# A change to a kernel

A Trainium2 kernel in raw Bass for eight cores. Each change is traced through the code before it is run; then its result is given, and at the end why.

## The inputs

From the reference program:

~~~python
kernel_name = 'mk_hybrid_d1_jaxref_r8_e373a1'
~~~

The reference program's inputs, by name, type and shape, before any split over the cores:

~~~text
L0_attn_a_x: float32 [2, 1024, 128]
L0_attn_a_W_q: float32 [128, 1024]
L0_attn_a_W_k: float32 [128, 1024]
L0_attn_a_W_v: float32 [128, 1024]
L0_attn_a_content_bias: float32 [16, 64]
L0_attn_a_relative_bias: float32 [16, 64]
L0_attn_a_W_rel: float32 [64, 64]
L0_attn_a_b_rel: float32 [64]
L0_attn_a_W_o: float32 [1024, 128]
L0_attn_a_b_o: float32 [128]
L0_attn_b_w_qkv: float32 [128, 384]
L0_attn_b_b_qkv: float32 [384]
L0_attn_b_w_out: float32 [128, 128]
L0_attn_b_b_out: float32 [128]
L0_ffn_W_r: float32 [128, 128]
L0_ffn_W_k: float32 [128, 128]
L0_ffn_W_v: float32 [128, 128]
L0_ffn_mu_r: float32 [128]
L0_ffn_mu_k: float32 [128]
~~~

## The kernel

This version passes the check below. Parts that the changes do not touch are left out, as marked.

~~~python
from contextlib import ExitStack
import numpy as np
import concourse.bass as bass
from concourse import mybir
P = 128
E = 128
NB, NT = 2, 1024
CORES = 8
QUARTERS = CORES // NB
OWN = NT // QUARTERS
NQ = OWN + 1
BLK = NT // P
H, D = 16, 64
NP_ = H // 2
# ... lines 15 to 24 left out
HH = H // HALVES
# ... lines 26 to 37 left out
UNIT_SLOTS = [(0, 4), (3, 2), (0, 3)]
KEY_BLOCKS = [1, 2, 3, 4, 5, 0, 6, 7]
KEY_POS = [(0, 3), (3, 2), (5, 3)]
KEY_SLOTS = [(0, 3), (3, 2), (0, 3)]
# ... lines 42 to 51 left out
QSEL = 3
# ... lines 53 to 65 left out
REST = [("bo", E), ("bout", E), ("wr_t", E), ("wk_t", E), ("wv2_t", E), ("mu", 2), ("wqkv", 3 * E), ("wq_swap", E),
        ("bkv", 2 * E), ("bq", 2), ("rot_cos", BLK * DB), ("rot_sin", BLK * DB), ("wout", NP_ * E),
        ("cos_q", NQ), ("sin_q", NQ), ("keep", BLK), ("has_prev", 1), ("in_quad", QUADS)]
# ... lines 69 to 89 left out
def layouts(i):
# ... lines 91 to 100 left out
    whole = {
# ... lines 102 to 110 left out
        "wout": w_out,
# ... lines 112 to 117 left out
    for core in range(CORES):
# ... lines 119 to 122 left out
        at = order[FIRST_Q:FIRST_Q + NQ]
# ... lines 124 to 133 left out
def need(eng, semaphore, n):
    if n > 0:
        eng.wait_ge(semaphore, n)
def program(nc, ins, out_dram, xn_dram, rel_dram, rotated_dram):
    ctx = ExitStack()
    with ctx:
# ... lines 140 to 143 left out
        def sems(text):
            return [sem(name) for name in text.split()]
        ps = ctx.enter_context(nc.psum_tensor("ps", [P, 8, 512], F32))
# ... lines 147 to 156 left out
        R = {n: rest_in[:, s] for n, s in rest_at.items()}
        wout = R["wout"].rearrange("p (g e) -> p g e", e=E)
# ... lines 159 to 175 left out
        xw = sb("xw", [P, NC * NW * E + 2 * (NQ - OWN) * NP_])
        xwin = xw[:, 0:NC * NW * E].rearrange("p (c w e) -> p c w e", c=NC, w=NW)
        qt = sb("qt", [P, 2, CH])
        kt = sb("kt", [P, 2, 2, CK])
# ... lines 180 to 182 left out
        arena = sb("arena", [P, 2 * 2 * BLK * NQ])
# ... lines 184 to 200 left out
        kbuf = sb("kbuf", [P, 2 * SLOTS * E + NT])
        kf, kneg = (kbuf[:, k * SLOTS * E:(k + 1) * SLOTS * E].rearrange("p (k e) -> p k e", e=E) for k in range(2))
        kT = kbuf[:, 2 * SLOTS * E:]
        g_rel = kbuf[:, 0:RELW]
        c_rel = kbuf[:, RELW:2 * RELW]
        cd_rel = kbuf[0:D, 2 * RELW:3 * RELW]
        relkey = kbuf[:, 3 * RELW:3 * RELW + 2 * DELTAS]
        late = sb("late", [P, 2 * SLOTS * E + 2 * BLK * E])
        k_turn = late[:, 0:2 * SLOTS * E].rearrange("p (a t) -> p a t", a=2)
        rk = late[:, 2 * SLOTS * E:2 * SLOTS * E + BLK * E].rearrange("p (k e) -> p k e", e=E)
        v_tok = late[:, 2 * SLOTS * E + BLK * E:].rearrange("p (k e) -> p k e", e=E)
        mq = xw[:, 0:QUADS * NQ].rearrange("p (i t) -> p i t", t=NQ)
        rqx = xw[:, QUADS * NQ:QUADS * NQ + NP_ * NQ].rearrange("p (g t) -> p g t", g=NP_)
        rm_flat = rm[:].rearrange("p k a w h -> p (k a w h)")
        EARLY_POS = KEY_POS[0][1]
        LATE_POS = BLK - EARLY_POS
        r_early = rm_flat[:, 0:EARLY_SLOTS * ROWG * NQ].rearrange("p (k h t) -> p k h t", k=EARLY_SLOTS, h=ROWG)
        r_late = arena[:, 0:LATE_SLOTS * ROWG * NQ].rearrange("p (k h t) -> p k h t", k=LATE_SLOTS, h=ROWG)
        FEATS = ROWG * DB * DB
        pt_flat = pt[:].rearrange("p g t -> p (g t)")
        wf_of = lambda v, n: v.rearrange("p (h k a d) -> p h k a d", h=ROWG, k=n, a=DB)
        wf_early = [wf_of(pt_flat[:, i * EARLY_POS * FEATS:(i + 1) * EARLY_POS * FEATS], EARLY_POS) for i in range(QUADS - 1)]
        after_early = (QUADS - 1) * EARLY_POS * FEATS
        after_ring = LATE_SLOTS * ROWG * NQ
        wf_late = [wf_of(pt_flat[:, after_early:after_early + LATE_POS * FEATS], LATE_POS)]
        wf_late += [wf_of(arena[:, after_ring + i * LATE_POS * FEATS:after_ring + (i + 1) * LATE_POS * FEATS], LATE_POS) for i in range(QUADS - 2)]
        wf_late += [wf_of(wvo[:].rearrange("p h e -> p (h e)"), BLK)]
        z_early = band[:, 0:(NP_ // 2) * NQ].rearrange("p (g t) -> p g t", t=NQ)
        sm_flat, pr_flat = (t[:].rearrange("p a k h w -> p (a k h w)") for t in (sm, pr))
        q_neg = sm_flat[:, 0:2 * NQ].rearrange("p (a t) -> p a t", a=2)
        q_rot = sm_flat[:, 2 * NQ:3 * NQ]
        q_elu = pr_flat[:, 0:2 * NQ].rearrange("p (a t) -> p a t", a=2)
        qt_flat = qt[:].rearrange("p a t -> p (a t)")
# ... lines 234 to 242 stand in the diff
        kt_bufs = [kt[:, b] for b in range(2)] + [late[:, b * 2 * CK:(b + 1) * 2 * CK].rearrange("p (a t) -> p a t", a=2) for b in range(2)]
        qt_bufs = [qt[:, b] for b in range(2)] + [late[:, 4 * CK:4 * CK + CH], fx[:].rearrange("p k t -> p (k t)")[:, BLK * (1 + P) - CH:]]
        x_loaded = [sem(f"x_loaded{half}") for half in range(2)]
        wq_t_loaded = [sem(f"wq_t_loaded{half}") for half in range(2)]
        ident_loaded, fold_loaded, band_loaded, mask_loaded, value_loaded, rest_loaded = sems(
            "ident_loaded fold_loaded band_loaded mask_loaded value_loaded rest_loaded")
        kt_cleared = sem("kt_cleared")
        cleared, weights_ready, residual_ready = sems("cleared weights_ready residual_ready")
        idle_zeroed = sem("idle_zeroed")
        st0, mv0, lnv0, rstd0, xt_ps, xt_ev, xt_halo = sems("st0 mv0 lnv0 rstd0 xt_ps xt_ev xt_halo")
        xn0 = [sem(f"xn0_{half}") for half in range(2)]
        guard_stored, xn_stored = sems("guard_stored xn_stored")
        win_in = [sem(f"win_in{c}") for c in range(NC)]
        relkey_ps, relkey_ev, cd_ready, g_ps, g_ev, c_ps, c_ev, r_ps, r_ev = sems(
            "relkey_ps relkey_ev cd_ready g_ps g_ev c_ps c_ev r_ps r_ev")
        REL_PARTS = [(0, 0, 2), (0, 2, 4), (1, 0, 4)]
        rel_stored = [sem(f"rel_stored{g}") for g in range(len(REL_PARTS))]
        rm_in = [sem(f"rm_in{g}") for g in range(len(REL_PARTS))]
        rel_stored_late = sem("rel_stored_late")
        rm_in_late = [sem(f"rm_in_late{half}") for half in range(HALVES)]
        rm_dve, rm_pool = sems("rm_dve rm_pool")
        wvo_ps, wvo_ev = sems("wvo_ps wvo_ev")
        (q_ps, q_ev, k_ps, k_ev, s_ps, s_added, mx_done, sub_done, exp_done, sum_done, rec_done, norm_done, pt_ps, pt_ev,
         pv_ps, ze_ev, zo_ev, y_ps, x1_done) = sems(
            "q_ps q_ev k_ps k_ev s_ps s_added mx_done sub_done exp_done sum_done rec_done norm_done pt_ps pt_ev "
            "pv_ps ze_ev zo_ev y_ps x1_done")
        (f_st, f_mv, f_ln, f_rstd, f_xh, f_tps, f_tev, f_prevd, f_mixd, f_kps, f_rps, f_relu, f_sq, f_abs, f_exp, f_l1, f_ls, f_sig,
         f_vps, f_gate, f_out, f_back) = sems(
            "f_st f_mv f_ln f_rstd f_xh f_tps f_tev f_prevd f_mixd f_kps f_rps f_relu f_sq f_abs f_exp f_l1 f_ls f_sig f_vps f_gate f_out "
            "f_back")
        (b_st, b_mv, b_ln, b_rstd, b_xh, b_tps, b_tev, b_kps, b_vps, b_k, b_min, b_v, b_exp, b_elu, b_kt, b_t2, b_rot,
         key_kept) = sems(
# ... lines 275 to 282 stand in the diff
        flat = lambda v: v.rearrange("p k e -> p (k e)")
        blocks = lambda v: v.rearrange("p (k e) -> p k e", e=E)
        def unit_rows(u):
            first, n = UNITS[u]
            slot, whole = UNIT_SLOTS[u]
            return first, n, slice(slot + whole - n, slot + whole), slice(first * P, (first + n) * P)
        def unit_blocks(u):
            first, n = UNITS[u]
            return [0, 6, 7] if u == 2 else list(range(first, first + n))
        def unit_all(u):
            slot, n = UNIT_SLOTS[u]
            return n, slice(slot, slot + n)
        def key_rows(u):
            pos, n = KEY_POS[u]
            slot = KEY_SLOTS[u][0]
            return pos, n, slice(slot, slot + n)
        GATE_BANK, KEY_BANK, MID_BANK = (3, 0, 0), (4, 3, 3), (3, 3, 3)
        K_BANK, V_BANK = ((4, 0), (0, 0), (0, 0)), ((3, 0), (0, 2), (3, 0))
        def part(bank, k, n):
            return ps[:, bank, k * P:(k + n) * P]
        def gate_bank(u, k, n):
            return part(GATE_BANK[u], k, n)
        def key_bank(u, k, n):
            return part(KEY_BANK[u], k, n)
        def mid_bank(u, k, n):
            return part(MID_BANK[u], k, n)
        def k_bank(u, k, n):
            return part(K_BANK[u][0], K_BANK[u][1] + k, n)
        def v_bank(u, k, n):
            return part(V_BANK[u][0], V_BANK[u][1] + k, n)
        STEPS = [(k, 0) for k in range(CB)] + [(k, 1) for k in range(CB)]
        NS = len(STEPS)
        WINS = P // SUB // 2
        def step_view(c, v, par):
            if c == 0:
                k, part = divmod(v, 2)
                first = k * P + part * WINS * SUB
# ... lines 320 to 329 left out
        ACT_BANK, Z_BANKS, OUT_BANK, QUERY_BANKS = 5, (2, 4), 3, (2, 7)
        x4 = ps[:, OUT_BANK, 0:QSEL * E].rearrange("p (k e) -> p k e", e=E)
# ... lines 332 to 360 left out
        def _(sp):
# ... lines 362 to 372 left out
            def store_rel(g):
                half, lo, hi = REL_PARTS[g]
                sp.wait_ge(r_ev, half * CB + hi)
                dst = rel_dram[half, lo * P:hi * P, :].rearrange("(k p) w -> p k w", p=P)
                sp.dma_start(dst, rel_sb[:, lo:hi, half, :]).then_inc(rel_stored[g], 16)
            def load_windows(half, lo, hi, signal):
                for j in range(P // SUB):
                    src = bass.AP(tensor=rel_dram.tensor, offset=(half * NT + lo * P + j * SUB) * HALFW,
                                  ap=[[HALFW - HH, SUB], [P * HALFW, hi - lo], [1, WIN * HH]])
                    sp.dma_start(rm[j * SUB:(j + 1) * SUB, lo:hi, half].rearrange("p k w h -> p k (w h)"), src).then_inc(signal, 16)
# ... lines 383 to 413 left out
            for r in range(ROWG):
                by_quad = bass.AP(tensor=rotated_dram.tensor, offset=r * DB * NQ, ap=[[ROWG * DB * NQ, QUADS], [NQ, DB], [1, NQ]])
# ... lines 416 to 418 left out
            for pair in range(NP_):
                src = rotated_dram[pair * 2 * DB:(pair + 1) * 2 * DB, :].unsqueeze(1).broadcast_to([2 * DB, DB, NQ])
                sp.dma_start(rqx[:, pair, :], src).then_inc(rot_in, 16)
# ... lines 422 to 425 left out
        def _(pool):
            g = nc.gpsimd
            for view in (relkey, fx[:, 0, 0:1]):
                g.memset(view, 0.0).then_inc(cleared, 1)
            for view in (ones[:], one[:]):
                g.memset(view, 1.0).then_inc(cleared, 1)
            def prepare_weights():
                g.wait_ge(rest_loaded, 16)
                g.tensor_scalar(mu_rest[:], R["mu"], -1.0, 1.0, ALU.mult, ALU.add).then_inc(weights_ready, 1)
                g.wait_ge(weights_ready, 1)
                for k, w in enumerate((R["wr_t"], R["wk_t"])):
                    g.tensor_scalar(mixed_w[:, k, 0, :], w, R["mu"][:, k:k + 1], None, ALU.mult)
                    ins_ = g.tensor_scalar(mixed_w[:, k, 1, :], w, mu_rest[:, k:k + 1], None, ALU.mult)
# ... lines 439 to 441 left out
                g.tensor_tensor(x_tok[:], x_tok[:], R["bo"].unsqueeze(1).broadcast_to([P, BLK, E]), ALU.add).then_inc(residual_ready, 1)
            def add_mask(k, half):
                v = rm[:, k, half]
                g.tensor_tensor(v, v, mask[:, k, :].unsqueeze(2).broadcast_to(list(v.shape)), ALU.add).then_inc(rm_pool, 1)
# ... lines 446 to 449 left out
            def norm(n):
                v = pr[:, n % 2].rearrange("p k h w -> p (k h) w")
                g.wait_ge(rec_done, n + 1)
                g.tensor_tensor(v, v, rtot[:, n % 2].unsqueeze(2).broadcast_to([P, CB * 2, WIN]), ALU.mult).then_inc(norm_done, 1)
            def residual_first():
                n = UNITS[0][1]
                g.wait_ge(f_gate, 1)
                g.tensor_tensor(x_tok[:, 0:n, :], f_e[:, 0:n], x1[:, 0:n], ALU.add).then_inc(f_out, 1)
            def rotation(u):
                pos, n, at = key_rows(u)
                g.wait_ge(b_elu, u + 1)
                need(g, b_rot, u)
# ... lines 462 to 465 left out
                g.tensor_tensor(t1, src, table(rot_cos[:, pos:pos + n, :], DB), ALU.mult)
                for odd in range(2):
                    ins_ = g.tensor_tensor(t2[:, :, :, odd::2], src[:, :, :, 1 - odd::2],
                                           table(rot_sin[:, pos:pos + n, odd::2], DB // 2), ALU.mult)
                ins_.then_inc(b_t2, 1)
                g.wait_ge(b_t2, u + 1)
                g.tensor_tensor(rk[:, pos:pos + n].rearrange("p k (h d) -> p k h d", d=DB), t1, t2, ALU.add).then_inc(b_rot, 1)
            def features(dst, quad, pos, n, signal):
                for r in range(ROWG):
                    head = r * QUADS + quad
                    at = slice(head * DB, (head + 1) * DB)
                    ins_ = g.tensor_tensor(dst[:, r],
                                           rk[:, pos:pos + n, at].unsqueeze(3).broadcast_to([P, n, DB, DB]),
                                           v_tok[:, pos:pos + n, at].unsqueeze(2).broadcast_to([P, n, DB, DB]), ALU.mult)
                ins_.then_inc(signal, 1)
            def early_features(i):
                features(wf_early[i], EARLY_QUADS[i], 0, EARLY_POS, wf_first)
            def late_features(quad, pos, n):
                at = pos - (EARLY_POS if quad in EARLY_QUADS else 0)
                features(wf_late[quad][:, :, at:at + n], quad, pos, n, wf_next)
            def bias_rows():
                g.wait_ge(f_out, 1)
                g.tensor_tensor(xq, x_tok[:, 0:QSEL, :], R["bout"].unsqueeze(1).broadcast_to([P, QSEL, E]), ALU.add).then_inc(xq_biased, 1)
            def turn_queries():
                g.wait_ge(qp_swap, 1)
                g.tensor_scalar(q_neg[:, 1, :], q_elu[:, 1, :], 0.0, None, ALU.min).then_inc(qp_neg, 1)
                g.tensor_scalar(q_elu[:, 1, :], q_elu[:, 1, :], 0.0, None, ALU.max).then_inc(qp_turn, 1)
                g.wait_ge(qp_turn, 1)
                g.wait_ge(qp_exp, 2)
                g.tensor_tensor(q_elu[:, 1, :], q_elu[:, 1, :], q_neg[:, 1, :], ALU.add).then_inc(qp_turn, 1)
                g.wait_ge(qp_turn, 2)
                g.wait_ge(qp_elu, 1)
                g.tensor_tensor(q_rot, q_elu[:, 0, :], R["cos_q"], ALU.mult)
                g.tensor_tensor(q_turn, q_elu[:, 1, :], R["sin_q"], ALU.mult).then_inc(qp_turn, 1)
                g.wait_ge(qp_turn, 3)
                g.tensor_tensor(q_rot, q_rot, q_turn, ALU.add).then_inc(qp_rot, 1)
            def gather(pair):
                quad, slot = divmod(pair, 2)
                g.wait_ge(z_ev, 2 * (2 + quad) + slot + 1)
                if quad in EARLY_QUADS[:2]:
                    g.tensor_tensor(z_sb[:, slot, :], z_sb[:, slot, :], z_early[:, pair - 2, :], ALU.add).then_inc(z_whole, 1)
# ... lines 507 to 512 stand in the diff
                ins_ = g.tensor_scalar(xn[:, k, :], x_tok[:, k, :], mv[:, k, 0:1], rstd[:, k:k + 1], ALU.subtract, ALU.mult)
            ins_.then_inc(xn0[1], 1)
            g.wait_ge(xn0[1], 1)
            for b in range(2, 4):
                g.memset(kt_bufs[b][D:P, 0, :], 0.0).then_inc(kt_cleared, 1)
                g.memset(kt_bufs[b][0:D, 1, :], 0.0).then_inc(kt_cleared, 1)
            g.wait_ge(kt_cleared, 4)
            g.wait_ge(mask_loaded, 16)
            g.wait_ge(rm_in[0], 64)
            add_mask(1, 0)
            g.wait_ge(rm_in[1], 64)
            add_mask(3, 0)
            for c in range(NC):
                for p in range(NP_ + 1):
                    if p < NP_:
                        sub_max(c * NP_ + p)
                    if (c, p) == (0, 2):
                        g.wait_ge(rm_in[2], 64)
                        add_mask(1, 1)
                    if (c, p) == (0, 3):
                        add_mask(3, 1)
                    if p >= 1:
                        norm(c * NP_ + p - 1)
                    if (c, p) == (1, 4):
                        residual_first()
                if c == 0:
                    prepare_weights()
                    for half in range(HALVES):
                        g.wait_ge(rm_in_late[half], 64)
                        for k in range(CB, BLK):
                            add_mask(k, half)
                    g.wait_ge(rm_pool, CB + HALVES * CB)
                    g.wait_ge(rm_dve, CB)
                    g.memset(idle_late, 0.0).then_inc(idle_zeroed, 1)
            rotation(0)
            turn_queries()
            g.wait_ge(b_v, 1)
            g.wait_ge(b_rot, 1)
            g.wait_ge(pv_ps, NC * NS)
            for i in range(len(EARLY_QUADS)):
# ... lines 553 to 559 stand in the diff
            late_features(0, *KEY_POS[1])
            rotation(2)
            g.wait_ge(b_v, 3)
            g.wait_ge(b_rot, 3)
            g.wait_ge(x1_done, 4)
            late_features(0, *KEY_POS[2])
            late_features(1, EARLY_POS, LATE_POS)
            g.wait_ge(rot_in, 16 * NP_)
            gather(0)
            gather(1)
            late_features(2, EARLY_POS, LATE_POS)
# ... lines 571 to 578 stand in the diff
            def stay_warm(idle, n, bank):
                for _ in range(n):
                    t.matmul(ps[:, bank, :], idle[:, 0:P], idle, start=True, stop=True)
            t.wait_ge(idle_zeroed, 1)
            stay_warm(idle_early, WARM_START[0], 7)
            t.wait_ge(fold_loaded, 16)
            t.matmul(ps[:, 2, 0:DELTAS], fold[0:D, fold_at["w_rel"]], fold[0:D, fold_at["enc"]], start=True, stop=True).then_inc(relkey_ps, 1)
            stay_warm(idle_early, WARM_START[1], 7)
            def constant_rows():
                t.wait_ge(cleared, CLEARED)
                t.wait_ge(cd_ready, 1)
                for half in range(HALVES):
                    mm = t.matmul(ps[:, half, 0:HALFW], ones[:], cd_rel[:, half * HALFW:(half + 1) * HALFW], start=True, stop=True)
                mm.then_inc(c_ps, 1)
            def folded_keys(half):
                t.wait_ge(wq_t_loaded[half], 16)
                for g in range(HH // 2):
                    col = g * 2 * DELTAS
                    mm = t.matmul(ps[:, 3 + half, col:col + 2 * DELTAS], wq_t[:, half * HH // 2 + g, :], relkey, start=True, stop=True)
                mm.then_inc(g_ps, 1)
            def turn_rows(half):
                t.wait_ge(xn0[half], 1)
                for k in range(CB):
                    mm = t.transpose(ps[:, 6 + half, k * P:(k + 1) * P], xn[:, half * CB + k, :], ident[:])
                mm.then_inc(xt_ps, 1)
            def relative_half(k, half, bank):
                return t.matmul(ps[:, bank, 0:HALFW], xT[:, HALO + k * P:HALO + (k + 1) * P],
                                g_rel[:, half * HALFW:(half + 1) * HALFW], start=True, stop=True)
            def relative(k):
                relative_half(k, 0, R_LATE[k])
                relative_half(k, 1, R_LATE[k] + 1).then_inc(r_ps, 1)
            t.wait_ge(ident_loaded, 16)
            turn_rows(0)
            t.wait_ge(relkey_ev, 1)
# ... lines 613 to 627 left out
            def proj(c, p):
                n = c * NP_ + p
                need(t, q_ev, n)
                t.matmul(ps[:, 0, :], wq[:, p * P:(p + 1) * P], xT[:, HALO + c * CH:HALO + (c + 1) * CH], start=True, stop=True).then_inc(q_ps, 1)
                need(t, k_ev, n - 1 if n < AHEAD[0] else n)
# ... lines 633 to 636 left out
            def scores(c, p):
# ... lines 638 to 640 left out
                need(t, s_added, n - 1)
# ... lines 642 to 650 left out
            def turn_probs(c, p):
                n = c * NP_ + p
                t.wait_ge(norm_done, n + 1)
                need(t, pt_ev, n)
# ... lines 655 to 657 left out
            def value_weights(k):
                for g in range(HH // 2):
                    for par in range(2):
                        rows = slice(par * D, (par + 1) * D)
                        pair = k * HH // 2 + g
                        mm = t.matmul(ps[:, 3 + par, g * P:(g + 1) * P], wv_t[rows, pair, :], wo[rows, pair, :], start=True, stop=True)
                mm.then_inc(wvo_ps, 1)
            def weigh_values(c, v):
                n = c * NS + v
                evicted = n if (c, v) == (1, NS - 1) else n - 1
                need(t, ze_ev, evicted)
                need(t, zo_ev, evicted)
                k, part = divmod(v, 2) if c == 0 else STEPS[v]
                windows = range(part * WINS, (part + 1) * WINS) if c == 0 else range(P // SUB)
                pairs = slice(0, NP_) if c == 0 else slice(part * 4, part * 4 + 4)
# ... lines 673 to 687 left out
            def turn_in(u):
                first, n, at, _ = unit_rows(u)
                t.wait_ge(f_xh, u + 1)
                need(t, f_ls, u)
# ... lines 692 to 703 left out
            def key(u):
                first, n, at, _ = unit_rows(u)
                if u == 1:
                    t.wait_ge(r_dve, len(FOURTH))
# ... lines 708 to 731 left out
            def turn_mid(u):
# ... lines 733 to 735 left out
                need(t, f_gate, u + 1 if u else 0)
# ... lines 737 to 765 left out
            def project_query(k):
                t.wait_ge(b_tev, 1)
                w = (R["wqkv"][:, 0:E], R["wq_swap"])[k]
                t.matmul(ps[:, QUERY_BANKS[k], 0:NQ], w, x3[:, FIRST_Q:FIRST_Q + NQ], start=True, stop=True).then_inc(qp_ps, 1)
            def den(n):
# ... lines 771 to 775 left out
                bank = fourth_bank(n)
                users = [k for k in range(n) if fourth_bank(k) == bank]
                if users and users[-1] not in ALL_ACT:
                    t.wait_ge(r_dve, divided(users[-1]) + 1)
                need(t, ln_done, n)
                for r in range(ROWG):
                    rows = slice(r * P // ROWG, (r + 1) * P // ROWG)
                    mm = t.matmul(ps[:, ACT_BANK + r if r < ACT_ROWS else bank, 0:NQ], kT[rows, pos * P:(pos + 1) * P], mq[rows, quad, :],
                                  start=True, stop=True)
                    if r == (ACT_ROWS - 1 if n < STEPS_B - 1 else 1):
                        mm.then_inc(den_a, 1)
                mm.then_inc(den_d, 1)
            def z(n):
                phase = phase_of(n)
                first, end = PHASES[phase]
                if n in (0, EARLY) or weights_for(n) > weights_for(n - 1):
                    t.wait_ge(wf_first if n < EARLY else wf_next, weights_for(n))
                if n not in ALL_ACT and n < STEPS_B - 1:
                    t.wait_ge(r_dve, divided(n) + 1)
                t.wait_ge(r_act, n + 1)
                for pair in range(2):
                    if n == STEPS_B - 1 and pair:
                        t.wait_ge(r_dve, divided(n) + 1)
                        t.wait_ge(r_act, n + 2)
                    if n == first:
                        need(t, z_ev, 2 * phase - 1 + pair)
                    for h in range(2):
                        r = 2 * pair + h
                        mm = t.matmul(ps[h * D:(h + 1) * D, Z_BANKS[pair], 0:NQ], feature_weights(n, r), recips(n)[:, r, :],
                                      start=(n == first), stop=(n == end - 1))
                    if n == end - 1:
                        mm.then_inc(z_ps, 1)
            def residual():
                t.wait_ge(b_v, len(UNITS))
# ... lines 810 to 824 stand in the diff
            BEHIND = {1: turn_in, 2: gate_key, 3: value}
            t.wait_ge(band_loaded, 16)
            t.wait_ge(r_ev, CB)
            t.wait_ge(xt_ev, 2)
            t.wait_ge(xt_halo, 2)
            proj(0, 0)
            t.wait_ge(r_ev, HALVES * CB)
            for p in range(1, AHEAD[0]):
                proj(0, p)
            for c in range(NC):
                for p in range(NP_):
                    scores(c, p)
                    if c == 0 and p in (3, 4):
                        t.wait_ge(value_loaded, 16)
                        need(t, wvo_ev, 2 * (p - 3))
                        value_weights(p - 3)
                    if p + AHEAD[c] < NP_:
                        proj(c, p + AHEAD[c])
                    if c == 0 and p == NP_ - 3:
                        proj(1, 0)
                    if c == 0 and p == NP_ - 1:
                        proj(1, 1)
                    if p >= 2:
                        if c == 1 and p == 2:
                            t.wait_ge(x1_done, 2)
                            t.wait_ge(rest_loaded, 16)
                        if c == 1 and p == NP_ - 1:
                            t.wait_ge(win_in[c], 32)
                            t.wait_ge(pt_ev, c * NP_ + NP_ // 2)
                            t.wait_ge(k_ev, NC * NP_)
                            weigh_values(c, 0)
                        turn_probs(c, p - 2)
                    if c == 1 and p in BEHIND:
                        BEHIND[p](0)
# ... lines 859 to 913 left out
            t.wait_ge(r_dve, 4)
# ... lines 915 to 924 left out
            z(0)
            value(1)
            den(6)
            turn_in(2)
            z(1)
            gate_mixed(2)
            turn_mid(1)
            z(2)
            key_mixed(2)
            project(1)
            value(2)
            den(7)
            z(3)
            turn_keys(1)
            den(8)
            z(4)
            z(5)
            turn_mid(2)
            den(9)
            project(2)
            z(6)
            z(7)
            den(10)
            turn_keys(2)
            z(8)
            residual()
            den(11)
            z(9)
            OUT_AFTER = {PHASE_ENDS[2 + quad] + after + k: 2 * quad + k for quad, after in ((0, 3), (1, 4), (2, 4)) for k in range(2)}
            for n in range(EARLY + 1, STEPS_B):
                if n + 2 < STEPS_B:
                    den(n + 2)
                z(n)
                if n in OUT_AFTER:
# ... lines 959 to 964 stand in the diff
            t.transpose(ps[:, 6, 0:P], xh4[:, 0, :], ident[:])
            for k in range(1, QSEL):
                mm = t.transpose(ps[:, 1, k * P:(k + 1) * P], xh4[:, k, :], ident[:])
            mm.then_inc(f_tps, 1)
            stay_warm(idle_late, WARM_END[2], 5)
            t.wait_ge(f_back, LAST)
            t.wait_ge(f_tev, LAST)
            t.wait_ge(weights_ready, 2)
            for back in range(2):
                mm = t.matmul(ps[:, 2, 0:OWN], mixed_w[:, 1, back, :], fx4[:, P - back:P - back + OWN], start=(back == 0), stop=(back == 1))
            mm.then_inc(f_kps, 1)
            for k in range(OWN // P):
                for back in range(2):
                    at = (k + 1) * P - back
                    mm = t.matmul(ps[:, 0, k * P:(k + 1) * P], fx4[:, at:at + P], mixed_w[:, 0, back, :], start=(back == 0), stop=(back == 1))
            mm.then_inc(f_rps, 1)
            stay_warm(idle_late, WARM_END[3], 5)
            t.wait_ge(f_sq, LAST)
            for k in range(OWN // P):
                mm = t.matmul(ps[:, 4, k * P:(k + 1) * P], k4[:, k, :], R["wv2_t"], start=True, stop=True)
            mm.then_inc(f_vps, 1)
        @block.scalar
        def _(act):
            a = nc.scalar
            a.preload_act_table_set("natural_log_exp_and_others")
            def keep_relkey():
                a.wait_ge(fold_loaded, 16)
                a.wait_ge(cleared, CLEARED)
                a.wait_ge(relkey_ps, 1)
                for h in range(2):
                    rows = slice(h * D, (h + 1) * D)
                    ins_ = a.activation(relkey[rows, h * DELTAS:(h + 1) * DELTAS], ps[rows, 2, 0:DELTAS], ACT.Identity,
                                        bias=fold[rows, fold_at["brel"]])
                ins_.then_inc(relkey_ev, 1)
# ... lines 999 to 1022 left out
            def evac_proj(c, p):
                n = c * NP_ + p
                buf = p % AHEAD[c]
                if n >= AHEAD[0]:
                    a.wait_ge(q_ps, n + 1)
                    need(a, s_ps, p - AHEAD[0] + 1 if c == 0 else n - 1 if p >= 2 else AHEAD[0] + p + 1)
# ... lines 1029 to 1034 left out
            def exp_s(c, p):
                n = c * NP_ + p
                a.wait_ge(sub_done, n + 1)
                need(a, pt_ps, n - 1)
# ... lines 1039 to 1046 left out
            def evac_even(c, v):
                a.wait_ge(pv_ps, c * NS + v + 1)
                need(a, y_ps, 2 * c)
# ... lines 1050 to 1153 left out
            def log(n):
                if n in ALL_ACT:
                    a.wait_ge(den_d, n + 1)
                    a.activation(recips(n)[:, ACT_ROWS, :], ps[:, fourth_bank(n), 0:NQ], ACT.Ln)
                else:
                    a.wait_ge(den_a, n + 1)
                a.activation(recips(n)[:, 0:ACT_ROWS, :], ps[:, ACT_BANK:ACT_BANK + ACT_ROWS, 0:NQ], ACT.Ln).then_inc(ln_done, 1)
            def inverse(n):
                v = recips(n)[:, 0:ROWG if n in ALL_ACT else ACT_ROWS, :]
                a.wait_ge(ln_done, n + 1)
                a.activation(v, v, ACT.Exp, scale=-1.0).then_inc(r_act, 1)
            def copy_sums(phase):
                for slot in range(2):
                    a.wait_ge(z_ps, 2 * phase + slot + 1)
                    if phase < 2:
                        dst = z_early[:, 2 * phase + slot, :]
                    else:
                        need(a, g_done, 2 * (phase - 3) + slot + 1)
                        dst = z_sb[:, slot, :]
                    a.copy(dst, ps[:, Z_BANKS[slot], 0:NQ]).then_inc(z_ev, 1)
# ... lines 1174 to 1181 left out
            a.activation(q_elu[:, 1, :], ps[:, QUERY_BANKS[1], 0:NQ], ACT.Identity, bias=R["bq"][:, 1:2]).then_inc(qp_swap, 1)
# ... lines 1183 to 1236 left out
            def last_step(rows, seen, step):
                v = recips(STEPS_B - 1)[:, rows, :]
                a.wait_ge(*seen)
                a.activation(v, ps[:, ACT_BANK + rows.start:ACT_BANK + rows.stop, 0:NQ], ACT.Ln).then_inc(ln_done, 1)
                a.wait_ge(ln_done, step)
                a.activation(v, v, ACT.Exp, scale=-1.0).then_inc(r_act, 1)
            last_step(slice(0, 2), (den_a, STEPS_B), STEPS_B)
            last_step(slice(2, ACT_ROWS), (den_d, STEPS_B), STEPS_B + 1)
            a.wait_ge(f_mv, LAST)
            a.activation(lnv[:, 0:QSEL], mv[:, 0:QSEL, 1], ACT.Ln, bias=eps[:, 0:1]).then_inc(f_ln, 1)
            a.wait_ge(f_ln, LAST)
            a.activation(rstd[:, 0:QSEL], lnv[:, 0:QSEL], ACT.Exp, scale=-0.5).then_inc(f_rstd, 1)
            a.preload_act_table_set("sigmoid_and_others")
            a.wait_ge(f_tps, LAST)
            a.copy(fx4[:, P:], ps[:, 1, P:QSEL * P]).then_inc(f_tev, 1)
# ... lines 1252 to 1255 left out
        def _(dve):
# ... lines 1257 to 1259 left out
            d.memset(kt[D:P, :, 0, :], 0.0).then_inc(cleared, 1)
            d.memset(kt[0:D, :, 1, :], 0.0).then_inc(cleared, 1)
# ... lines 1262 to 1271 left out
            def normalise_first():
                d.wait_ge(rstd0, 1)
                for k in range(CB):
                    ins_ = d.tensor_scalar(xn[:, k, :], x_tok[:, k, :], mv[:, k, 0:1], rstd[:, k:k + 1], ALU.subtract, ALU.mult)
                ins_.then_inc(xn0[0], 1)
            def evac_relative_half(k, half):
                d.wait_ge(r_ps, half * CB + k + 1)
                d.tensor_tensor(rel_sb[:, k, half], ps[:, R_BANKS[half][k], 0:HALFW], c_rel[:, half * HALFW:(half + 1) * HALFW],
                                ALU.add).then_inc(r_ev, 1)
            def evac_relative(k):
                bank = R_LATE[k]
                d.wait_ge(r_ps, HALVES * CB + k - CB + 1)
                d.tensor_tensor(rel_sb[:, k], ps[:, bank:bank + 2, 0:HALFW], c_rel.rearrange("p (a w) -> p a w", a=HALVES),
                                ALU.add).then_inc(r_ev, 1)
            def add_mask(k, half):
                v = rm[:, k, half]
                d.tensor_tensor(v, v, mask[:, k, :].unsqueeze(2).broadcast_to(list(v.shape)), ALU.add).then_inc(rm_dve, 1)
# ... lines 1289 to 1293 left out
            d.tensor_tensor(cd_rel.rearrange("p (a d h) -> p a d h", a=HALVES, h=HH),
                            relkey[0:D, 0:DELTAS].unsqueeze(1).unsqueeze(3).broadcast_to(shape),
                            fold[0:D, fold_at["rb_t"]].rearrange("p (a h) -> p a h", a=HALVES).unsqueeze(2).broadcast_to(shape),
                            ALU.mult).then_inc(cd_ready, 1)
# ... lines 1298 to 1304 left out
            def evac_query(p):
                d.wait_ge(q_ps, p + 1)
                d.tensor_scalar(qt_bufs[p], ps[:, 0, :], cb_pair[:, p:p + 1], None, ALU.add).then_inc(q_ev, 1)
# ... lines 1308 to 1315 left out
            def add_relative(c, p):
                n = c * NP_ + p
                d.wait_ge(s_ps, n + 1)
                need(d, exp_done, n - 1)
# ... lines 1320 to 1325 left out
                d.tensor_tensor(sm[:, p % 2], ps[:, 5 + p % 2, :].rearrange("p (k h w) -> p k h w", h=2, w=WIN),
                                rm[:, c * CB:(c + 1) * CB, 2 * p // HH, :, 2 * p % HH:2 * p % HH + 2].rearrange("p k w h -> p k h w"),
                                ALU.add).then_inc(s_added, 1)
                d.wait_ge(s_added, n + 1)
                d.tensor_reduce(mx[:, p % 2, :], sm[:, p % 2].rearrange("p k h w -> p (k h) w"), AX.X, ALU.max).then_inc(mx_done, 1)
            def total(c, p):
                n = c * NP_ + p
                d.wait_ge(exp_done, n + 1)
                d.tensor_reduce(tot[:, p % 2, :], pr[:, p % 2].rearrange("p k h w -> p (k h) w"), AX.X, ALU.add).then_inc(sum_done, 1)
                d.wait_ge(sum_done, n + 1)
                need(d, norm_done, n - 1)
                d.reciprocal(rtot[:, p % 2, :], tot[:, p % 2, :]).then_inc(rec_done, 1)
            def evac_odd(c, v):
                d.wait_ge(pv_ps, c * NS + v + 1)
                need(d, y_ps, 2 * c)
                d.tensor_copy(step_view(c, v, 1), step_bank(c, v, 1)).then_inc(zo_ev, 1)
            X1_OF = [(0, 2), (2, 3), (3, 4)]
            def first_sum(u):
# ... lines 1344 to 1349 left out
                for k, half in enumerate(range(*X1_OF[u])):
                    d.wait_ge(y_ps, half + 1)
                    d.tensor_tensor(x1[:, at.start + 2 * k:at.start + 2 * k + 2], blocks(ps[:, Y_BANKS[half // 2][half % 2], 0:2 * P]),
                                    x_tok[:, 2 * half:2 * half + 2, :], ALU.add).then_inc(x1_done, 1)
# ... lines 1354 to 1363 left out
            def normalise(u, col, n, slot, src, mv_s, rstd_s, xh_s):
                d.wait_ge(mv_s, u + 1)
                d.wait_ge(rstd_s, u + 1)
                for k in range(n):
                    ins_ = d.tensor_scalar(xh[:, slot + k, :], src(k), mv[:, col + k, 0:1], rstd[:, col + k:col + k + 1],
                                           ALU.subtract, ALU.mult)
# ... lines 1370 to 1373 left out
            def previous(u):
                first, n = UNITS[u]
                lo = max(first, 1)
                d.wait_ge(f_tev, u + 1)
                ins_ = d.tensor_tensor(fx[:, lo:first + n, 0], fx[:, lo - 1:first + n - 1, P], R["keep"][:, lo:first + n], ALU.mult)
# ... lines 1379 to 1381 left out
            def mix(u):
# ... lines 1383 to 1387 left out
                need(d, f_kps, u)
                for k in range(2):
                    d.tensor_scalar(blocks(f_prev[:, k, 0:n * P]), back, mu_rest[:, k:k + 1], None, ALU.mult).then_inc(f_prevd, 1)
                for k in range(2):
                    d.wait_ge(f_prevd, 2 * u + k + 1)
                    d.scalar_tensor_tensor(blocks(f_mix[:, k, 0:n * P]), now, R["mu"][:, k:k + 1], blocks(f_prev[:, k, 0:n * P]),
                                           ALU.mult, ALU.add).then_inc(f_mixd, 1)
# ... lines 1395 to 1402 left out
            def gate(u):
# ... lines 1404 to 1406 left out
                d.tensor_tensor(f_e[:, at], blocks(key_bank(u, 0, n)), f_e[:, at], ALU.mult).then_inc(f_gate, 1)
                if u:
                    d.wait_ge(f_gate, u + 1)
                    d.tensor_tensor(ffn_out(u), f_e[:, at], x1[:, at], ALU.add).then_inc(f_out, 1)
            def square_relu(dst, keys, n):
# ... lines 1412 to 1414 left out
                d.tensor_tensor(dst, dst, dst, ALU.mult).then_inc(f_sq, 1)
# ... lines 1416 to 1422 left out
            def shift_mid():
                d.wait_ge(b_mv, 1)
                d.wait_ge(b_rstd, 1)
                d.scalar_tensor_tensor(shift[:], mv[:, 0:CB, 0], -1.0, rstd[:, 0:CB], ALU.mult, ALU.mult).then_inc(shifted, 1)
            wide_bias = lambda k, n: R["bkv"][:, k * E:(k + 1) * E].unsqueeze(1).broadcast_to([P, n, E])
            def add_bias(u):
# ... lines 1429 to 1432 left out
                need(d, b_t2, min(u, 1))
                d.tensor_tensor(kf[:, at], blocks(k_bank(u, 0, n)), wide_bias(0, n), ALU.add).then_inc(b_k, 1)
                d.wait_ge(b_k, u + 1)
                d.tensor_scalar(kneg[:, at], kf[:, at], 0.0, None, ALU.min).then_inc(b_min, 1)
            def value_bias(u):
                pos, n, _ = key_rows(u)
                d.wait_ge(b_vps, u + 1)
                d.tensor_tensor(v_tok[:, pos:pos + n, :], blocks(v_bank(u, 0, n)), wide_bias(1, n), ALU.add).then_inc(b_v, 1)
            def elu_one(u):
                at = key_rows(u)[2]
                d.wait_ge(b_exp, u + 1)
                d.scalar_tensor_tensor(kf[:, at], kf[:, at], 0.0, kneg[:, at], ALU.max, ALU.add).then_inc(b_elu, 1)
            def split_query():
                for dst, bound, signal in ((q_neg, ALU.min, qp_neg), (q_elu, ALU.max, qp_pos)):
                    d.wait_ge(qp_ps, 1)
                    d.tensor_scalar(dst[:, 0, :], ps[:, QUERY_BANKS[0], 0:NQ], R["bq"][:, 0:1], 0.0, ALU.add, bound).then_inc(signal, 1)
            def mask_queries():
                d.wait_ge(qp_pos, 1)
                d.wait_ge(qp_exp, 1)
                d.tensor_tensor(q_elu[:, 0, :], q_elu[:, 0, :], q_neg[:, 0, :], ALU.add).then_inc(qp_elu, 1)
                d.wait_ge(qp_elu, 1)
                for quad in QUERY_TURN:
                    d.tensor_scalar(mq[:, quad, :], q_elu[:, 0, :], R["in_quad"][:, quad:quad + 1], None, ALU.mult).then_inc(mq_done, 1)
            def divide(n):
                d.wait_ge(den_d, n + 1)
                d.reciprocal(recips(n)[:, ACT_ROWS, :], ps[:, fourth_bank(n), 0:NQ]).then_inc(r_dve, 1)
# ... lines 1459 to 1500 left out
            evac_odd(1, 5)
            divide(0)
            divide(1)
            evac_odd(1, 6)
            divide(2)
            divide(3)
            first_sum(1)
            evac_odd(1, 7)
            norm_first(1)
            divide(4)
            mix(1)
            divide(5)
            log_sigmoid(1)
            first_sum(2)
            norm_first(2)
            gate(1)
            stats_mid(1)
            previous(2)
            norm_mid(1)
            divide(6)
            log_sigmoid(2)
            add_bias(1)
            value_bias(1)
            gate(2)
            elu_one(1)
            stats_mid(2)
            norm_mid(2)
            divide(9)
            add_bias(2)
            value_bias(2)
            elu_one(2)
            for n in range(EARLY + 1, STEPS_B):
                divide(n)
            for pair in range(NP_ - 2, NP_):
# ... lines 1535 to 1543 stand in the diff
            d.wait_ge(f_st, LAST)
            for k in range(QSEL):
                ins_ = d.bn_aggr(mv[:, k, :], stat[:, k, :])
            ins_.then_inc(f_mv, 1)
            d.wait_ge(f_mv, LAST)
            d.wait_ge(f_rstd, LAST)
            for k in range(QSEL):
                ins_ = d.tensor_scalar(xh4[:, k, :], x4[:, k, :], mv[:, k, 0:1], rstd[:, k:k + 1], ALU.subtract, ALU.mult)
            ins_.then_inc(f_xh, 1)
            d.wait_ge(f_tps, LAST)
            d.tensor_scalar(fx4[:, P - 1:P], ps[:, 6, P - 1:P], R["has_prev"], None, ALU.mult).then_inc(f_back, 1)
            own = slice(0, OWN // P)
            square_relu(flat(k4[:, own]), ps[:, 2, 0:OWN], LAST)
            d.wait_ge(f_sig, LAST)
            d.wait_ge(f_vps, LAST)
            d.tensor_tensor(s4[:, own], blocks(ps[:, 4, 0:OWN]), e4[:, own], ALU.mult).then_inc(f_gate, 1)
            d.wait_ge(f_gate, LAST)
            d.tensor_tensor(out_sb, s4[:, own], x4[:, 1:], ALU.add).then_inc(f_out, 1)
def kernel(**inputs):
    import concourse.bacc as bacc
    from concourse.bass_utils import run_bass_kernel_spmd
    nc = bacc.Bacc("TRN2", target_bir_lowering=False, num_devices=1)
    maps = layouts(inputs)
    ins = {k[3:]: nc.dram_tensor(k, v.shape, mybir.dt.from_np(v.dtype), kind="ExternalInput").ap() for k, v in maps[0].items()}
    out = nc.dram_tensor("out", [P, OWN // P, E], F32, kind="ExternalOutput").ap()
    xn = nc.dram_tensor("normalised", [NT + 2 * HALO, E], F32, kind="Internal").ap()
    rel = nc.dram_tensor("relative", [HALVES, NT, HALFW], F32, kind="Internal").ap()
    rotated = nc.dram_tensor("rotated", [P, NQ], F32, kind="Internal").ap()
    program(nc, ins, out, xn, rel, rotated)
    r = run_bass_kernel_spmd(nc, maps, core_ids=list(range(CORES)))
    parts = [np.asarray(r.results[c]["out"]).transpose(1, 0, 2).reshape(OWN, E) for c in range(CORES)]
    return np.concatenate(parts, 0).reshape(NB, NT, E)
~~~

## The check

Each version is built for the chip and then run in the instruction-level simulator with its race detector on. The run must end, and the outputs must be finite and agree with the reference within bounds. A version can fail by a data race, a semaphore race, a deadlock, NaN or inf, wrong values, a read of memory that it has not written, or a refusal by the build. The simulator fills memory that was never written with NaN and refuses most reads of bytes that still belong to an earlier tile.

## Change 1, to the kernel above

~~~diff
--- before.py
+++ after.py
@@ -234,9 +234,11 @@
         q_turn = qt_flat[:, 0:NQ]
         kt_flat = kt[:].rearrange("p a b t -> p (a b t)")
         z_sb = kt_flat[:, 0:2 * NQ].rearrange("p (s t) -> p s t", s=2)
-        g_pad = kt_flat[:, 2 * NQ:2 * NQ + 2 * QSEL * P].rearrange("p (s t) -> p s t", s=2)
-        g_sb = g_pad[:, :, P - 1:]
-        xq = kt_flat[:, 2 * NQ + 2 * QSEL * P:2 * NQ + 2 * QSEL * P + QSEL * E].rearrange("p (k e) -> p k e", e=E)
+        g_sb = kt_flat[:, 2 * NQ:4 * NQ].rearrange("p (s t) -> p s t", s=2)
+        last_row, xq_flat, extra, extra_part = (kt_flat[:, 4 * NQ + lo:4 * NQ + hi] for lo, hi in (
+            (0, P), (P, P + QSEL * E), (P + QSEL * E, P + QSEL * E + E), (P + QSEL * E + E, P + QSEL * E + 2 * E)))
+        xq = xq_flat.rearrange("p (k e) -> p k e", e=E)
+        g_extra = kt_flat[:, 4 * NQ + P + QSEL * E + 2 * E:4 * NQ + P + QSEL * E + 2 * E + NP_]
         xh4, k4, e4, s4 = (fbuf[:, k * CH:k * CH + QSEL * E].rearrange("p (k e) -> p k e", e=E) for k in range(1, 5))
         fx4 = fbuf[:, 5 * CH:5 * CH + QSEL * E]
         out_sb = fbuf[:, 6 * CH:6 * CH + OWN].rearrange("p (k e) -> p k e", e=E)
@@ -275,8 +277,10 @@
             "b_st b_mv b_ln b_rstd b_xh b_tps b_tev b_kps b_vps b_k b_min b_v b_exp b_elu b_kt b_t2 b_rot key_kept")
         (xq_biased, qp_ps, qp_neg, qp_exp, qp_pos, qp_swap, qp_elu, qp_turn, qp_rot, mq_done, rot_stored, rot_in) = sems(
             "xq_biased qp_ps qp_neg qp_exp qp_pos qp_swap qp_elu qp_turn qp_rot mq_done rot_stored rot_in")
-        (wf_first, wf_next, den_a, den_d, ln_done, r_act, r_dve, z_ps, z_ev, z_whole, g_done, g_last, o_ps) = sems(
-            "wf_first wf_next den_a den_d ln_done r_act r_dve z_ps z_ev z_whole g_done g_last o_ps")
+        (wf_first, wf_next, den_a, den_d, ln_done, r_act, r_dve, z_ps, z_ev, z_whole, g_done, g_last, o_ps,
+         extra_kept, extra_scaled, extra_added, extra_whole) = sems(
+            "wf_first wf_next den_a den_d ln_done r_act r_dve z_ps z_ev z_whole g_done g_last o_ps "
+            "extra_kept extra_scaled extra_added extra_whole")
         out_stored, shifted = sems("out_stored shifted")
         LAST = len(UNITS) + 1
         CLEARED = 6
@@ -507,6 +511,16 @@
                     g.wait_ge(z_whole, pair - 1)
                 need(g, o_ps, pair - 1)
                 g.tensor_tensor(g_sb[:, slot, :], z_sb[:, slot, :], rqx[:, pair, :], ALU.mult).then_inc(g_done, 1)
+                g.wait_ge(g_done, pair + 1)
+                g.tensor_copy(g_extra[:, pair:pair + 1], g_sb[:, slot, 0:1]).then_inc(extra_kept, 1)
+            def extra_rows(pair):
+                g.wait_ge(extra_kept, pair + 1)
+                part = extra_part if pair else extra
+                need(g, extra_added, pair - 1)
+                g.tensor_scalar(part, wout[:, pair, :], g_extra[:, pair:pair + 1], None, ALU.mult).then_inc(extra_scaled, 1)
+                g.wait_ge(extra_scaled, pair + 1)
+                if pair:
+                    g.tensor_tensor(extra, extra, extra_part, ALU.add).then_inc(extra_added, 1)
             g.wait_ge(rstd0, 2)
             g.wait_ge(mv0, 2)
             for k in range(CB, BLK):
@@ -553,7 +567,8 @@
                 early_features(i)
             bias_rows()
             g.wait_ge(s_added, NC * NP_)
-            g.memset(g_pad[:, :, 0:P - 1], 0.0).then_inc(cleared, 1)
+            g.memset(last_row[:, 0:P - 1], 0.0).then_inc(cleared, 1)
+            g.memset(last_row[:, P - 1:], 1.0).then_inc(cleared, 1)
             rotation(1)
             g.wait_ge(b_v, 2)
             g.wait_ge(b_rot, 2)
@@ -571,8 +586,12 @@
             gather(2)
             gather(3)
             late_features(3, 0, BLK)
+            for pair in range(4):
+                extra_rows(pair)
             gather(4)
             gather(5)
+            extra_rows(4)
+            extra_rows(5)
         @block.tensor
         def _(pe):
             t = nc.tensor
@@ -810,15 +829,17 @@
                 t.wait_ge(xq_biased, 1)
                 t.matmul(ps[:, OUT_BANK, 0:QSEL * E], ident[:], xq.rearrange("p k e -> p (k e)"), start=True, stop=False)
             def output(pair):
-                t.wait_ge(cleared, CLEARED + 1)
                 if pair < NP_ - 2:
                     t.wait_ge(g_done, pair + 1)
                 else:
                     t.wait_ge(g_last, pair - NP_ + 3)
-                for k in range(QSEL):
-                    mm = t.matmul(x4[:, k, :], g_pad[:, pair % 2, k * P:(k + 1) * P], wout[:, pair, :], start=False,
-                                  stop=(pair == NP_ - 1 and k == QSEL - 1))
+                for k in range(1, QSEL):
+                    mm = t.matmul(x4[:, k, :], g_sb[:, pair % 2, 1 + (k - 1) * P:1 + k * P], wout[:, pair, :], start=False, stop=False)
                 mm.then_inc(o_ps, 1)
+            def output_extra():
+                t.wait_ge(cleared, CLEARED + 2)
+                t.wait_ge(extra_whole, 2)
+                t.matmul(x4[:, 0, :], last_row, extra, start=False, stop=True).then_inc(o_ps, 1)
             def gate_key(u):
                 gate(u)
                 key(u)
@@ -959,6 +980,7 @@
                     output(OUT_AFTER[n])
             output(NP_ - 2)
             output(NP_ - 1)
+            output_extra()
             t.wait_ge(idle_zeroed, 2)
             stay_warm(idle_late, WARM_END[0] + WARM_END[1], 5)
             t.wait_ge(f_xh, LAST)
@@ -1535,9 +1557,15 @@
                 slot = pair % 2
                 d.wait_ge(z_ps, 2 * (len(PHASES) - 1) + slot + 1)
                 d.wait_ge(o_ps, NP_ - 2)
+                d.wait_ge(extra_kept, NP_ - 2)
                 d.wait_ge(rot_in, 16 * NP_)
                 d.tensor_tensor(g_sb[:, slot, :], ps[:, Z_BANKS[slot], 0:NQ], rqx[:, pair, :], ALU.mult).then_inc(g_last, 1)
-            d.wait_ge(o_ps, NP_)
+            d.wait_ge(extra_added, NP_ - 3)
+            for pair in range(NP_ - 2, NP_):
+                d.wait_ge(g_last, pair - NP_ + 3)
+                need(d, extra_whole, pair - NP_ + 2)
+                d.scalar_tensor_tensor(extra, wout[:, pair, :], g_sb[:, pair % 2, 0:1], extra, ALU.mult, ALU.add).then_inc(extra_whole, 1)
+            d.wait_ge(o_ps, NP_ + 1)
             for k in range(QSEL):
                 ins_ = d.bn_stats(stat[:, k, :], x4[:, k, :])
             ins_.then_inc(f_st, 1)
~~~

### Trace

1. Hunks in order.
 - Views: `g_pad` goes. `g_sb` becomes `kt_flat[2*NQ:4*NQ]`. `last_row`, `xq`, `extra`, `extra_part` and `g_extra` follow it.
 - Semaphores: `extra_kept`, `extra_scaled`, `extra_added` and `extra_whole` are added.
 - Pool `gather`: a wait on `g_done` and a one-column copy to `g_extra`. New `extra_rows`.
 - Pool memsets: `last_row` gets 127 zeros and a one, with two increments of `cleared`.
 - Pool tail: `extra_rows(0..3)` before `gather(4)`, `extra_rows(4)` and `(5)` after `gather(5)`.
 - PE `output`: only k = 1, 2, and the `cleared` wait is gone. `output_extra` is new, called after `output(7)`.
 - DVE: a wait on `extra_kept`, two `scalar_tensor_tensor` for pairs 6 and 7, and the `o_ps` wait becomes 9.

2. Does the algebra hold? NQ = 257, P = 128. In the old form block 0 used pad columns 0..127, of which 0..126 were zero and 127 was g column 0. So x4 block 0 received only row 127 = sum over partitions of g[p,0]·wout[p,pair,e]. The new `extra[p,e]` sums g[p,0]·wout[p,pair,e] over pairs. `last_row` as the stationary operand has a one only in column 127, so `matmul(x4[:, 0, :], last_row, extra)` gives row 127 the partition sum and the others zero. Equal up to rounding order.

3. Blocks 1 and 2: the old column k·128 of the pad was g column k·128−127, that is 1 and 129. The new slices are `1 + (k - 1) * P:1 + k * P` = 1..128 and 129..256. These match, and 257 is the exact end.

4. Space inside `kt_flat`. `z_sb` 0..513, `g_sb` 514..1027, `last_row` 1028..1155, `xq` 1156..1539, `extra` 1540..1667, `extra_part` 1668..1795, `g_extra` 1796..1803. None overlap. The old end was 1666. The `kt` tile holds 4·CK elements; CK's line is left out. A key chunk feeding a CH = 512 query chunk (score bank 512 wide, xT with a halo) has at least 512 columns, which gives 2048 ≥ 1804.

5. Are these bytes still being read as keys? `bias_rows()` writes `xq` after `g.wait_ge(pv_ps, NC * NS)`. The last value steps follow every scores matmul in PE order, and PE matmuls complete in program order, so keys are read out. The memsets come later still, after `s_added` 16. `extra`, `extra_part` and `g_extra` are written later again on Pool. ACT's key writes were consumed by those score matmuls. Closed by the `pv_ps` wait.

6. `cleared`: Pool does 4 (relkey, fx column, two ones), DVE 2 for `kt`; CLEARED = 6. The two late memsets make 8, and `output_extra` waits `CLEARED + 2` = 8. The zero and the one occupy disjoint columns, 127 and 1, so all of `last_row` is written. `output` no longer reads padding, so its dropped wait protected nothing it still reads. A wait at 6 cannot borrow the late increments while an early one is missing: relkey and the other early clears feed the scores that Pool has already waited for.

7. `gather`, pair 0: the product raises `g_done` to 1, Pool waits for 1, the copy of `g_sb[:, 0, 0:1]` gives `extra_kept` 1. Pair 1 likewise with 2. Pair 2 writes slot 0 again: could copy 0 still be reading? Nothing waits `extra_kept` there. Both are Pool instructions over the same partitions. The Trainium skill's GPSIMD engine page warns that consecutive Pool instructions are no barrier between Q7 cores, yet each core takes its own 16 partitions and goes to the next instruction only after its share of the previous one. The overwrite is on the same core's partitions, and Pool has by then waited for `g_done` 2, raised by the product of pair 1, issued after copy 0, so copy 0's read precedes it. The PE read of slot 0 is covered by `need(g, o_ps, 1)`. For pair 5, `need` asks `o_ps` 4, which is output(3). Fine.

8. `extra_rows`. Pair 0: waits `extra_kept` 1, writes `extra`, waits `extra_scaled` 1. Pair 1: `need(…, 0)` does nothing, writes `extra_part`, waits 2, adds, `extra_added` 1. Pair 2: waits `extra_added` 1 before overwriting `extra_part`, and this also covers the next add's read of `extra`. Pair 5: waits `extra_kept` 6, `extra_added` 4, then ends at `extra_added` 5. `extra_scaled` ends at 6. `wout` is in the rest load, for which Pool waited in `prepare_weights`.

9. DVE, pairs 6 and 7: the products overwrite both slots. Their PE readers are covered by `o_ps` 6, Pool's column copies by `extra_kept` 6 (NP_ − 2). Then `extra_added` 5 (NP_ − 3) equals the final count and gives the finished `extra`. Pair 6: waits `g_last` 1, whose product wrote the scalar; `extra_whole` 1. Pair 7: waits `g_last` 2 and `extra_whole` 1, so the in-place accumulator is settled. The Vector page's warning that a statistic used as the next scalar is read stale without a semaphore is met by the `g_last` waits. All SBUF inputs start at partition 0, so the different-quadrant hang does not arise.

10. Could the engines block in a ring? Pool's `extra_rows` waits only on Pool's own counts. `gather(4)` needs `o_ps` 3, which needs output(2), released by `g_done` 3, already issued. DVE needs `o_ps` 6 from output(5), released by `gather(5)`. PE output(6), (7) need `g_last` 1 and 2, given before DVE waits `extra_added`. `output_extra` needs `extra_whole` 2; DVE needs no further `o_ps` for that. Then `o_ps` becomes 9 and `d.wait_ge(o_ps, NP_ + 1)` passes. No ring.

11. PSUM accumulation. `residual()` starts 384 columns with `start=True`; every later matmul in this bank among printed ones is `start=False` on the same columns, so adds land. The single stop now sits on block 0 instead of block 2. The PSUM page says `last_mm` has no observable effect; before, blocks 0 and 1 had no stop of their own either. DVE reads x4 only after `o_ps` 9, so no collision on the bank.

12. Legality: Pool touches SBUF only; scalars are [P,1]; the matmul operands are 128 by 128. Four more semaphores on roughly 140 stay below the 256 on the core, of which some are reserved.

13. Weighing: no fault found. The riskiest access is the DVE overwrite of `g_sb` while Pool copies column 0, closed by `d.wait_ge(extra_kept, NP_ - 2)`; next is the Pool reuse of a slot, closed by Pool's own `g_done` waits. The unseen CK line and any left-out alias of `kt` are the remaining doubt. The forecast is that the version should pass.

Verdict before the run: it passes the check (chance of passing: 88 in 100).

### Result

The version passed the check. It also gave the right result on a Trainium2 chip.

## Why change 1 passed

A near version failed with a data race:

~~~text
RaceCondition: Single-core race (core 0)
WRITE(kt) without proper synchronization with prior op READ(kt) which is Pool instruction #145, but this WRITE is only synchronized with Pool instructions through #144.
Prior Instruction I-374 :  PL TensorCopy wait:S[g_done]>=6 out=[dt.float32@kt_set+1801:[[2176, 128], [1, 1]]] in=[dt.float32@kt_set+771:[[2176, 128], [1, 1]]]  update:S[extra_kept]++1
Current Instruction I-2841 : DVE TensorTensor wait:S[rot_in]>=128 out=[dt.float32@kt_set+771:[[2176, 128], [1, 257]]] in=[dt.float32@ps_set+2048:[[4096, 128], [1, 257]], dt.float32@xw_set+2827:[[4112, 128], [1, 257]]] op=AluOpType.mult  update:S[g_last]++1
~~~

From that version to this one:

~~~diff
--- before.py
+++ after.py
@@ -1558,4 +1558,5 @@
                 d.wait_ge(z_ps, 2 * (len(PHASES) - 1) + slot + 1)
                 d.wait_ge(o_ps, NP_ - 2)
+                d.wait_ge(extra_kept, NP_ - 2)
                 d.wait_ge(rot_in, 16 * NP_)
                 d.tensor_tensor(g_sb[:, slot, :], ps[:, Z_BANKS[slot], 0:NQ], rqx[:, pair, :], ALU.mult).then_inc(g_last, 1)
~~~

The place that could most easily break is column 0 of each `g_sb` slot. The change gives it a new reader on Pool, `g.tensor_copy(g_extra[:, pair:pair + 1], g_sb[:, slot, 0:1])`, while DVE later writes the pair 6 and 7 products over the same slots.

`d.wait_ge(o_ps, NP_ - 2)` (6) covers PE's reads. It reaches Pool only through `t.wait_ge(g_done, pair + 1)`, that is through the product of `gather(5)` and not the copy issued after it. PE can finish `output(5)` while that copy is still pending.

The near version shows this. The read is I-374, Pool instruction #145, from `kt` offset 771 (514 + 257, slot 1) to offset 1801 (1796 + 5). The write is I-2841 on offset 771, ordered "only synchronized with Pool instructions through #144". On a chip, losing that race could put pair 7's column in place of pair 5's; not run.

`d.wait_ge(extra_kept, NP_ - 2)` waits for all six copies and closes it. The deciding rule comes from the message and the code: an order gained through one Pool instruction does not cover a later one.

The trace in hindsight. The step that decided it is 9, with 13: "Pool's column copies by `extra_kept` 6". Its count is right, and the near version's race is exactly that pair.

Step 6 has a false reason, "relkey and the other early clears feed the scores": the `fx[:, 0, 0:1]` clear does not. The wait for 8 needs no such reason, since it asks for all eight increments. What keeps the waits at 6 honest is that Pool issues the late memsets only after `s_added` 16, and the scores behind that count need the rows of `constant_rows`, which itself begins with `t.wait_ge(cleared, CLEARED)`.

Step 4 rested on the left-out CK line. The message's row of 2176 elements settles it, since 1804 fit. Step 7's slot reuse within Pool rests on Pool's own `g_done` waits, each raised by a product issued after the copy whose slot is next overwritten; all operands start at partition 0. The chip run gave the right result, which agrees but does not by itself prove that order.

To carry over. When a value that one engine produces gains an extra compute reader issued after the producer, check that whoever later overwrites it waits, directly or through other engines, on that reader's own count or on the count of a later compute instruction or drain of the reader's engine, since a wait inherited through consumers that waited only for the producer stops at the producer.
